# A change to a kernel

A Trainium2 kernel in raw Bass. Each change is traced through the code before it is run; then its result is given, and at the end why.

## The inputs

From the reference program:

~~~python
kernel_name = 'mk_adj_resnorm_d2_adj_r2_0b7c56'
~~~

The reference program's inputs, by name, type and shape:

~~~text
x: float32 [64, 128, 128]
adj: int32 [64, 128, 128]
nodemask: float32 [64, 128]
L0_gnn_W_fwd: float32 [128, 128]
L0_gnn_W_bwd: float32 [128, 128]
L0_gnn_W_loop: float32 [128, 128]
L0_gnn_Wg_fwd: float32 [128, 128]
L0_gnn_Wg_bwd: float32 [128, 128]
L0_gnn_Wg_loop: float32 [128, 128]
L0_gnn_b_fwd: float32 [39, 128]
L0_gnn_b_bwd: float32 [39, 128]
L0_gnn_b_loop: float32 [1, 128]
L0_gnn_bg_fwd: float32 [39, 128]
L0_gnn_bg_bwd: float32 [39, 128]
L0_gnn_bg_loop: float32 [1, 128]
L1_gnn_W: float32 [128, 128]
L1_gnn_a: float32 [256]
~~~

## The kernel

This version passes the check below.

~~~python
import concourse.bass as bass
from concourse import mybir
from contextlib import ExitStack
F32 = mybir.dt.float32
BF16 = mybir.dt.bfloat16
I32 = mybir.dt.int32
ALU = mybir.AluOpType
ACT = mybir.ActivationFunctionType
X_AXIS = mybir.AxisListType.X
B, N, D = 64, 128, 128
G = 4
GROUPS = B // G
RING = 4
AGES = 5
RELATIONS = 39
EPS = 1e-5
SLOPE = 0.2
MASKED = -2.0 ** 126
FLOOR = -1e30
WARM_PRODUCTS = (7, 3)
PARTS = 3
TERMS = PARTS * G * 2
class Group:
    def __init__(self, quad, offset, live=True):
        self.quad, self.offset, self.live = quad, offset, live
        self.slot = offset % RING
        self.half = offset % 2
        self.done = RING * quad + offset + 1
        self.loads = 16 * (quad + offset // RING + 1)
        self.stores = 16 * (2 * quad + offset // 2 + 2)
    def back(self, n):
        return Group(self.quad, self.offset - n)
def steps(engine, quad0, body, after_first=None):
    def step(quad, j, k):
        groups = []
        for age in range(AGES):
            live = k is None or 0 <= k - age < GROUPS
            groups.append(Group(quad, j - age, live))
        body(*groups)
    for k in range(RING):
        step(quad0, k, k)
        if k == 0 and after_first:
            after_first()
    with engine.Fori(quad0 + 1, quad0 + GROUPS // RING) as quad:
        for j in range(RING):
            step(quad, j, None)
    for j in range(AGES - 1):
        step(quad0 + GROUPS // RING, j, GROUPS + j)
def wait_reuse(engine, semaphore, count):
    if not isinstance(count, int) or count > 0:
        engine.wait_ge(semaphore, count)
def gnn_kernel(nc, x_both, adj, loop_weights, loop_biases, w_dir, wT_dir, wgT_dir, rel_bias, att_weights,
               selectors, out):
    extra_dram = nc.dram_tensor("relation_messages", [N, B, D], F32, kind="Internal").ap()
    ctx = ExitStack()
    with ctx:
        def sb(name, shape, dt=F32):
            return ctx.enter_context(nc.sbuf_tensor(name, shape, dt))
        def sem(name):
            return ctx.enter_context(nc.semaphore(name))
        x_sb = sb("x_sb", [128, RING, 2, G, 128])
        adj_sb = sb("adj_sb", [N, RING, G, N], I32)
        extra_sb = sb("extra_sb", [N, RING, G, D])
        gate_sb = sb("gate_sb", [N, 2, G, D])
        vals_sb = sb("vals_sb", [N, 2, G, D])
        one_sb = sb("one_sb", [N, 2, G, N])
        zero_sb = sb("zero_sb", [N, RING, G, N], BF16)
        sum_sb = sb("sum_sb", [N, 2, G, D])
        y_sb = sb("y_sb", [N, RING, G, D])
        stats1 = sb("stats1", [N, 2, G, 6])
        mv1 = sb("mv1", [N, 2, G, 2])
        norm1 = sb("norm1", [N, RING, 2, G])
        yT_sb = sb("yT_sb", [D, 2, G, N])
        wh_sb = sb("wh_sb", [N, RING, G, D + 2])
        parts_sb = sb("parts_sb", [N, 2, PARTS, G, 2], BF16)
        rest_sb = sb("rest_sb", [N, 2, G, 2])
        rows_sb = sb("rows_sb", [TERMS, 2, N], BF16)
        slope_sb = sb("slope_sb", [N, 2, G, N])
        logit_sb = sb("logit_sb", [N, 2, G, N])
        rowmax = sb("rowmax", [N, 2, G])
        negmax = sb("negmax", [N, 2, G])
        e_sb = sb("e_sb", [N, 2, G, N])
        rowsum = sb("rowsum", [N, 2, G])
        safesum = sb("safesum", [N, 2, G])
        y_scale = sb("y_scale", [N, 2, G])
        eT_sb = sb("eT_sb", [N, 2, G, N])
        z_sb = sb("z_sb", [N, 2, G, D])
        stats2 = sb("stats2", [N, 2, G, 6])
        mv2 = sb("mv2", [N, 2, G, 2])
        norm2 = sb("norm2", [N, 2, 5, G])
        out_sb = sb("out_sb", [N, 2, G, D])
        adj_over = sb("adj_over", [N, 2, G, N])
        adj_sum = sb("adj_sum", [N, 2])
        adj_total = sb("adj_total", [N, 1])
        adj_high = sb("adj_high", [N, 1])
        flag_sb = sb("flag_sb", [1, 1], I32)
        ident_bf = sb("ident_bf", [128, 128], BF16)
        masked_ident = sb("masked_ident", [128, 128], BF16)
        sel_f = sb("sel_f", [TERMS, 2, G, N])
        sel = sb("sel", [TERMS, 2, G, N], BF16)
        ones_f = sb("ones_f", [128, 1])
        ones_bf = sb("ones_bf", [128, 128], BF16)
        zeros_f = sb("zeros_f", [128, 128])
        zero_cols = sb("zero_cols", [N, G, 2])
        neg_one = sb("neg_one", [N, 1])
        act_warm = sb("act_warm", [N, 1])
        neg_half = sb("neg_half", [N, G])
        eps_sb = sb("eps_sb", [N, G])
        loop_in = sb("loop_in", [D, 3 * D])
        whg = sb("whg", [D, 2 * D])
        att_in = sb("att_in", [D, 4 * D + 4])
        w1u = sb("w1u", [D, D + 2])
        wdir_sb = sb("wdir_sb", [D, 2, D])
        wgTdir_sb = sb("wgTdir_sb", [D, 2, D])
        whg_dir = sb("whg_dir", [D, 2, 2 * D])
        bias_in = sb("bias_in", [128, 2 * D])
        bias_rest = sb("bias_rest", [128, 2 * D])
        bias_part = sb("bias_part", [128, PARTS, 2 * D], BF16)
        bias_bf = sb("bias_bf", [128, 2 * D], BF16)
        rel_adj = sb("rel_adj", [N, N], I32)
        rel_xT = sb("rel_xT", [D, N])
        rel_adjf = sb("rel_adjf", [N, N])
        rel_adjT = sb("rel_adjT", [N, N])
        rel_hg = sb("rel_hg", [N, 2, 2 * D])
        rel_rows = sb("rel_rows", [N, 2, 2 * D])
        rel_pre = sb("rel_pre", [N, 2, 2 * D])
        rel_gate = sb("rel_gate", [N, 2, D])
        rel_mask = sb("rel_mask", [N, 2, N])
        rel_vals = sb("rel_vals", [N, 2, D])
        rel_id = sb("rel_id", [N, 1])
        rel_out = sb("rel_out", [N, D])
        w_sb, wgT_sb, wT_sb = (loop_in[:, i * D:(i + 1) * D] for i in range(3))
        ident, centre_sb, watt_sb = (att_in[:, i * D:(i + 1) * D] for i in range(3))
        a_sb = att_in[:, 3 * D:3 * D + 2]
        w1u_raw = att_in[:, 3 * D + 2:4 * D + 4]
        def bank(name, free=(512,), dt=F32):
            return ctx.enter_context(nc.psum_tensor(name, [128, *free], dt))
        ps_t0 = bank("ps_t0", (G, 128))
        ps_t1 = bank("ps_t1", (G, 128))
        ps_hg = [bank(f"ps_hg{i}", (2, 256)) for i in range(2)]
        ps_o = bank("ps_o", (G, 128))
        ps_w0 = bank("ps_w0")
        ps_w1 = bank("ps_w1")
        ps_m = bank("ps_m", (G, 128))
        wh_ps = [t[:, 0:2 * (D + 2)].rearrange("p (b d) -> p b d", b=2) for t in (ps_w0, ps_w1)]
        rows_ps = ps_w0[0:TERMS, 384:448].bitcast(BF16)
        logit_ps = ps_w1[:, :].rearrange("p (b d) -> p b d", b=G)
        s_x = [sem(f"x_in{i}") for i in range(RING)]
        s_adj = [sem(f"adj_in{i}") for i in range(RING)]
        s_extra = [sem(f"extra_in{i}") for i in range(RING)]
        s_stored = [sem(f"stored{i}") for i in range(2)]
        s_w0, s_w1 = sem("loop_weights_in"), sem("loop_biases_in")
        s_w2, s_w3 = sem("attention_weights_in"), sem("selectors_in")
        names = ("hg_ready0 hg_ready1 gate_ready0 gate_ready1 vals0_ready vals_ready one_ready zero_ready over_ready total_ready "
                 "o_ready sum_ready y_ready stats1_ready mv1_ready var1_ready rstd1_ready "
                 "yT_ready yT_copied wh_ready0 wh_ready1 wh_copied hi_ready rest_ready mid_ready parts_ready "
                 "rows_ready rows_copied logit_ready slope_ready lrelu_ready rowmax_ready negmax_ready e_ready eT_ready "
                 "eT_copied m_ready safesum_ready y_scale_ready square_ready eps_ready z_ready stats2_ready mv2_ready negmean2_ready var2_ready "
                 "rstd2_ready out_ready")
        s = {name: sem(name) for name in names.split()}
        s_const = sem("constants_ready")
        s_setup_pe = sem("setup_products")
        s_setup_dve = sem("setup_copies")
        s_flag = sem("flag_steps")
        s_dir_in, s_dir_pe, s_dir_dve = sem("dir_weights_in"), sem("dir_products"), sem("dir_copies")
        s_rel_in, s_rel_rows, s_rel_store = sem("rel_in"), sem("rel_rows_in"), sem("rel_stored")
        s_rel_pe, s_rel_dve, s_rel_act = sem("rel_products"), sem("rel_vector"), sem("rel_gates")
        REL_PE = RELATIONS + 5
        REL_DVE = 4 * RELATIONS + 4
        LOOP_COPIES = 8
        block = ctx.enter_context(nc.Block())
        @block.sync
        def _(sp):
            QUADS = GROUPS // RING
            def load(g, first):
                wait_reuse(sp, s["vals_ready"], g.back(RING).done)
                wait_reuse(sp, s["y_ready"], g.back(RING).done)
                wait_reuse(sp, s["zero_ready"], g.back(RING).done)
                wait_reuse(sp, s["one_ready"], g.back(RING).done)
                wait_reuse(sp, s["over_ready"], g.back(RING).done)
                at = RING * (g.quad - first) + g.offset
                sp.dma_start(x_sb[:, g.slot].rearrange("p t b n -> p (t b n)"), x_both[:, bass.ds(at, 1), :])\
                    .then_inc(s_x[g.slot], 16)
                sp.dma_start(adj_sb[:, g.slot], adj[:, bass.ds(at * G, G), :]).then_inc(s_adj[g.slot], 16)
                if first:
                    sp.dma_start(extra_sb[:, g.slot], extra_dram[:, bass.ds(at * G, G), :])\
                        .then_inc(s_extra[g.slot], 16)
            def store(g, first):
                at = RING * (g.quad - first) + g.offset
                sp.wait_ge(s["out_ready"], g.done)
                sp.dma_start(out[:, bass.ds(at * G, G), :], out_sb[:, g.half]).then_inc(s_stored[g.half], 16)
            def run(first):
                load(Group(first, 0), first)
                load(Group(first, 1), first)
                for j in range(RING):
                    load(Group(first, j + 2), first)
                with sp.Fori(first + 1, first + QUADS - 1) as quad:
                    for j in range(RING):
                        load(Group(quad, j + 2), first)
                        store(Group(quad, j - RING), first)
                last = first + QUADS - 1
                for j in range(RING):
                    if j < 2:
                        load(Group(last, j + 2), first)
                    store(Group(last, j - RING), first)
                for j in range(RING):
                    store(Group(last, j), first)
                end = Group(last, RING - 1)
                for g in (end.back(1), end):
                    sp.wait_ge(s_stored[g.half], g.stores)
            for half in s_stored:
                sp.sem_inc(half, 16)
            sp.dma_start(loop_in[:, :], loop_weights).then_inc(s_w0, 16)
            run(0)
            sp.wait_ge(s_flag, 4)
            some = sp.value_load(flag_sb[0:1, 0:1], min_val=0, max_val=N)
            with sp.If(some > 0):
                sp.dma_start(wdir_sb[:, :, :], w_dir).then_inc(s_dir_in, 16)
                sp.dma_start(wgTdir_sb[:, :, :], wgT_dir).then_inc(s_dir_in, 16)
                sp.dma_start(whg_dir[:, :, 0:D], wT_dir).then_inc(s_dir_in, 16)
                with sp.Fori(0, B) as b:
                    group, graph = b // G, b % G
                    wait_reuse(sp, s_rel_store, 16 * b)
                    sp.dma_start(rel_xT[:, :], x_both[:, bass.ds(group, 1), bass.ds(graph * N + G * D, N)])\
                        .then_inc(s_rel_in, 16)
                    sp.dma_start(rel_adj[:, :], adj[:, bass.ds(b, 1), :]).then_inc(s_rel_in, 16)
                    with sp.Fori(0, RELATIONS) as r:
                        sp.wait_ge(s_rel_act, RELATIONS * b + r)
                        sp.wait_ge(s_rel_pe, REL_PE * b + r + 4)
                        sp.dma_start(rel_rows[:, :, :].rearrange("p a d -> p (a d)"),
                                     rel_bias[bass.ds(r, 1), :].broadcast_to([128, 4 * D]))\
                            .then_inc(s_rel_rows, 16)
                    sp.wait_ge(s_rel_dve, REL_DVE * (b + 1))
                    sp.dma_start(extra_dram[:, bass.ds(b, 1), :], rel_out[:, :]).then_inc(s_rel_store, 16)
                sp.wait_ge(s_rel_store, 16 * B)
                run(QUADS)
        @block.tensor
        def _(pe):
            def warm(products):
                for _ in range(products):
                    nc.tensor.matmul(ps_m[:, :, :], ones_bf[:, :], ones_bf[:, :].unsqueeze(1).broadcast_to([128, G, 128]),
                                     start=True, stop=True)
            pe.wait_ge(s_const, 4)
            warm(WARM_PRODUCTS[0])
            pe.wait_ge(s_w0, 16)
            nc.tensor.matmul(ps_o[:, 0, :], w_sb, wgT_sb, start=True, stop=True).then_inc(s_setup_pe, 1)
            warm(WARM_PRODUCTS[1])
            pe.wait_ge(s_w2, 16)
            nc.tensor.matmul(ps_m[:, 0, 0:2], watt_sb, a_sb, start=True, stop=True).then_inc(s_setup_pe, 1)
            pe.wait_ge(s_setup_dve, LOOP_COPIES)
            def attention_weights():
                pe.wait_ge(s_setup_dve, LOOP_COPIES + 2)
                nc.tensor.matmul(ps_m[:, 1:3, :].rearrange("p a b -> p (a b)")[:, 0:D + 2], centre_sb, w1u_raw,
                                 start=True, stop=True).then_inc(s_setup_pe, 1)
            both_biases = bias_bf[0:96, :].unsqueeze(1).broadcast_to([96, 2, 2 * D])
            def h_g(a, p):
                nc.tensor.matmul(ps_hg[p][:, :, :], ones_bf[0:96, :], both_biases, start=True, stop=False)
                for i in range(2):
                    last = nc.tensor.matmul(ps_hg[p][:, i, :], x_sb[:, a.slot, 1, 2 * p + i, :], whg[:, :],
                                            start=False, stop=(i == 1))
                last.then_inc(s[f"hg_ready{p}"], 1)
            def body(a, b, c, d, e):
                if a.live:
                    pe.wait_ge(s_x[a.slot], a.loads)
                    wait_reuse(pe, s["vals0_ready"], b.done)
                    h_g(a, 0)
                if b.live:
                    pe.wait_ge(s["one_ready"], b.done)
                    pe.wait_ge(s["vals_ready"], b.done)
                    wait_reuse(pe, s["y_ready"], c.done)
                    for i in range(G):
                        last = nc.tensor.matmul(ps_o[:, i, :], one_sb[:, b.half, i, :], vals_sb[:, b.half, i, :],
                                                start=True, stop=True)
                    last.then_inc(s["o_ready"], 1)
                if a.live and not d.live:
                    h_g(a, 1)
                if c.live:
                    pe.wait_ge(s["parts_ready"], c.done)
                    pe.wait_ge(s["wh_copied"], c.done)
                    nc.tensor.transpose(rows_ps, parts_sb[:, c.half].rearrange("n p b t -> n (p b t)"),
                                        ident_bf[:, :]).then_inc(s["rows_ready"], 1)
                if d.live:
                    pe.wait_ge(s["e_ready"], d.done)
                    wait_reuse(pe, s["eT_copied"], e.done)
                    for i in range(G):
                        last = nc.tensor.transpose(ps_t1[:, i, :], e_sb[:, d.half, i, :], ident)
                    last.then_inc(s["eT_ready"], 1)
                if c.live:
                    pe.wait_ge(s["zero_ready"], c.done)
                    pe.wait_ge(s["rows_copied"], c.done)
                    nc.tensor.matmul(logit_ps, masked_ident[:, :], zero_sb[:, c.slot], start=True, stop=False)
                    nc.tensor.matmul(logit_ps, rows_sb[:, c.half, :], sel[:, 0], start=False, stop=False)
                    for i in range(G):
                        last = nc.tensor.matmul(logit_ps[:, i, :], sel[:, 1, i, :], rows_sb[:, c.half, :],
                                                start=False, stop=(i == G - 1))
                    last.then_inc(s["logit_ready"], 1)
                if b.live:
                    pe.wait_ge(s["y_ready"], b.done)
                    wait_reuse(pe, s["yT_copied"], c.done)
                    for i in range(G):
                        last = nc.tensor.transpose(ps_t0[:, i, :], y_sb[:, b.slot, i, :], ident)
                    last.then_inc(s["yT_ready"], 1)
                if d.live:
                    pe.wait_ge(s["eT_copied"], d.done)
                    wait_reuse(pe, s["z_ready"], e.done)
                    for i in range(G):
                        last = nc.tensor.matmul(ps_m[:, i, :], eT_sb[:, d.half, i, :], wh_sb[:, d.slot, i, 0:D],
                                                start=True, stop=True)
                    last.then_inc(s["m_ready"], 1)
                if b.live:
                    pe.wait_ge(s["yT_copied"], b.done)
                    wait_reuse(pe, s["rows_copied"], c.done)
                    for p in range(2):
                        if p == 1:
                            wait_reuse(pe, s["lrelu_ready"], c.done)
                        for i in range(2):
                            last = nc.tensor.matmul(wh_ps[p][:, i, :], yT_sb[:, b.half, 2 * p + i, :], w1u[:, :],
                                                    start=True, stop=True)
                        last.then_inc(s[f"wh_ready{p}"], 1)
                if a.live and d.live:
                    h_g(a, 1)
            steps(pe, 0, body, attention_weights)
            pe.wait_ge(s_flag, 2)
            pe.wait_ge(s["yT_copied"], GROUPS)
            nc.tensor.matmul(ps_t0[0:1, 0, 0:1], adj_high[:, :], ones_f[:, :], start=True, stop=True)\
                .then_inc(s_flag, 1)
            pe.wait_ge(s_flag, 4)
            some = pe.value_load(flag_sb[0:1, 0:1], min_val=0, max_val=N)
            with pe.If(some > 0):
                pe.wait_ge(s_dir_in, 48)
                for i in range(2):
                    last = nc.tensor.matmul(ps_o[:, i, :], wdir_sb[:, i, :], wgTdir_sb[:, i, :], start=True, stop=True)
                last.then_inc(s_dir_pe, 1)
                pe.wait_ge(s_dir_dve, 1)
                with pe.Fori(0, B) as b:
                    pe.wait_ge(s_rel_in, 32 * b + 32)
                    pe.wait_ge(s_rel_dve, REL_DVE * b + 1)
                    nc.tensor.transpose(ps_t1[:, 0, :], rel_adjf[:, :], ident).then_inc(s_rel_pe, 1)
                    for i in range(2):
                        nc.tensor.matmul(ps_hg[i][:, 0, :], rel_xT[:, :], whg_dir[:, i, :], start=True, stop=True)\
                            .then_inc(s_rel_pe, 1)
                    nc.tensor.matmul(ps_o[:, 0, :], zeros_f[:, :], zeros_f[:, :], start=True, stop=False)\
                        .then_inc(s_rel_pe, 1)
                    with pe.Fori(0, RELATIONS) as r:
                        pe.wait_ge(s_rel_dve, REL_DVE * b + 4 * r + 7)
                        nc.tensor.matmul(ps_o[:, 0, :], rel_mask[:, 0, :], rel_vals[:, 0, :], start=False, stop=False)
                        nc.tensor.matmul(ps_o[:, 0, :], rel_mask[:, 1, :], rel_vals[:, 1, :], start=False, stop=False)\
                            .then_inc(s_rel_pe, 1)
                    nc.tensor.matmul(ps_o[:, 0, :], zeros_f[:, :], zeros_f[:, :], start=False, stop=True)\
                        .then_inc(s_rel_pe, 1)
                    pe.wait_ge(s_rel_dve, REL_DVE * (b + 1))
                steps(pe, GROUPS // RING, body)
        @block.scalar
        def _(act):
            act.dma_start(bias_in[:, :], loop_biases.broadcast_to([128, 2 * D])).then_inc(s_w1, 16)
            act.dma_start(att_in[:, 0:4 * D + 2], att_weights).then_inc(s_w2, 16)
            act.dma_start(sel_f[:, :, :, :], selectors.rearrange("r (c b n) -> r c b n", c=2, b=G)).then_inc(s_w3, 16)
            act.wait_ge(s_const, 4)
            nc.scalar.activation(act_warm[:, :], neg_one[:, :], ACT.Tanh, scale=0.5)
            def gates(a, p):
                act.wait_ge(s[f"hg_ready{p}"], a.done)
                nc.scalar.activation(gate_sb[:, a.half, 2 * p:2 * p + 2, :], ps_hg[p][:, :, D:2 * D],
                                     ACT.Tanh, scale=0.5).then_inc(s[f"gate_ready{p}"], 1)
            def body(a, b, c, d, e):
                if d.live:
                    act.wait_ge(s["negmax_ready"], d.done)
                    for i in range(G):
                        last = nc.scalar.activation(e_sb[:, d.half, i, :], logit_sb[:, d.half, i, :], ACT.Exp,
                                                    bias=negmax[:, d.half, i:i + 1],
                                                    accum_out=rowsum[:, d.half, i:i + 1])
                    last.then_inc(s["e_ready"], 1)
                if c.live:
                    act.wait_ge(s["rows_ready"], c.done)
                    wait_reuse(act, s["logit_ready"], e.done)
                    nc.scalar.copy(rows_sb[:, c.half, :], rows_ps).then_inc(s["rows_copied"], 1)
                if a.live:
                    wait_reuse(act, s["vals_ready"], c.done)
                    gates(a, 0)
                if d.live:
                    act.wait_ge(s["eT_ready"], d.done)
                    nc.scalar.copy(eT_sb[:, d.half], ps_t1[:, :, :]).then_inc(s["eT_copied"], 1)
                if c.live:
                    act.wait_ge(s["logit_ready"], c.done)
                    wait_reuse(act, s["lrelu_ready"], e.done)
                    nc.scalar.mul(slope_sb[:, c.half], logit_ps, SLOPE).then_inc(s["slope_ready"], 1)
                if b.live:
                    act.wait_ge(s["yT_ready"], b.done)
                    wait_reuse(act, s["wh_ready1"], b.back(2).done)
                    nc.scalar.copy(yT_sb[:, b.half], ps_t0[:, :, :]).then_inc(s["yT_copied"], 1)
                if a.live:
                    if not d.live:
                        gates(a, 1)
                    act.wait_ge(s_adj[a.slot], a.loads)
                    wait_reuse(act, s["total_ready"], c.done)
                    nc.scalar.activation(adj_over[:, a.half], adj_sb[:, a.slot], ACT.Relu, bias=neg_one[:, :],
                                         accum_out=adj_sum[:, a.half:a.half + 1]).then_inc(s["over_ready"], 1)
                if b.live:
                    act.wait_ge(s["rstd1_ready"], b.done)
                    for i in range(G):
                        if i % 2 == 0:
                            act.wait_ge(s[f"wh_ready{i // 2}"], b.done)
                        last = nc.scalar.mul(wh_sb[:, b.slot, i, :], wh_ps[i // 2][:, i % 2, :],
                                             norm1[:, b.slot, 1, i:i + 1])
                    last.then_inc(s["wh_copied"], 1)
                if a.live and d.live:
                    gates(a, 1)
            steps(act, 0, body)
            act.wait_ge(s_flag, 4)
            some = act.value_load(flag_sb[0:1, 0:1], min_val=0, max_val=N)
            with act.If(some > 0):
                with act.Fori(0, B) as b:
                    with act.Fori(0, RELATIONS) as r:
                        act.wait_ge(s_rel_dve, REL_DVE * b + 4 * r + 5)
                        nc.scalar.activation(rel_gate[:, :, :], rel_pre[:, :, D:2 * D], ACT.Tanh, scale=0.5)\
                            .then_inc(s_rel_act, 1)
                steps(act, GROUPS // RING, body)
        @block.vector
        def _(dve):
            nc.vector.memset(bias_bf[:, :], 0.0).then_inc(s_const, 1)
            nc.vector.memset(ones_bf[:, :], 1.0).then_inc(s_const, 1)
            nc.vector.memset(neg_one[:, :], -1.0).then_inc(s_const, 1)
            dve.wait_ge(s_w1, 16)
            nc.vector.tensor_scalar(bias_in[:, 0:D], bias_in[:, 0:D], 0.5, None, ALU.mult).then_inc(s_setup_dve, 1)
            dve.wait_ge(s_setup_dve, 1)
            nc.vector.tensor_copy(bias_part[:, 0, :], bias_in[:, :]).then_inc(s_setup_dve, 1)
            dve.wait_ge(s_setup_dve, 2)
            nc.vector.tensor_tensor(bias_rest[:, :], bias_in[:, :], bias_part[:, 0, :], ALU.subtract)\
                .then_inc(s_setup_dve, 1)
            dve.wait_ge(s_setup_dve, 3)
            nc.vector.tensor_copy(bias_part[:, 1, :], bias_rest[:, :]).then_inc(s_setup_dve, 1)
            dve.wait_ge(s_setup_dve, 4)
            nc.vector.tensor_tensor(bias_part[:, 2, :], bias_rest[:, :], bias_part[:, 1, :], ALU.subtract)\
                .then_inc(s_setup_dve, 1)
            dve.wait_ge(s_setup_dve, 5)
            dve.wait_ge(s_const, 4)
            for part in range(PARTS):
                row = 32 * part
                last = nc.vector.tensor_copy(bias_bf[row:row + 1, :], bias_part[row:row + 1, part, :])
            last.then_inc(s_setup_dve, 1)
            dve.wait_ge(s_w0, 16)
            nc.vector.tensor_scalar(whg[:, 0:D], wT_sb, 0.5, None, ALU.mult).then_inc(s_setup_dve, 1)
            dve.wait_ge(s_setup_pe, 1)
            nc.vector.tensor_copy(whg[:, D:2 * D], ps_o[:, 0, :]).then_inc(s_setup_dve, 1)
            dve.wait_ge(s_w2, 16)
            nc.vector.tensor_copy(ident_bf[:, :], ident)
            nc.vector.tensor_scalar(masked_ident[:, :], ident, MASKED, None, ALU.mult)
            dve.wait_ge(s_w3, 16)
            nc.vector.tensor_copy(sel[:, :, :, :], sel_f[:, :, :, :]).then_inc(s_setup_dve, 1)
            dve.wait_ge(s_setup_pe, 2)
            nc.vector.tensor_copy(w1u_raw[:, D:D + 2], ps_m[:, 0, 0:2]).then_inc(s_setup_dve, 1)
            def attention_weights():
                dve.wait_ge(s_setup_pe, 3)
                nc.vector.tensor_copy(w1u[:, :], ps_m[:, 1:3, :].rearrange("p a b -> p (a b)")[:, 0:D + 2])\
                    .then_inc(s_setup_dve, 1)
            def values(a, p):
                dve.wait_ge(s[f"gate_ready{p}"], a.done)
                return nc.vector.scalar_tensor_tensor(
                    vals_sb[:, a.half, 2 * p:2 * p + 2, :], gate_sb[:, a.half, 2 * p:2 * p + 2, :], 1.0,
                    ps_hg[p][:, :, 0:D], ALU.add, ALU.mult)
            def body(a, b, c, d, e, extra=False):
                if a.live:
                    dve.wait_ge(s_adj[a.slot], a.loads)
                    wait_reuse(dve, s["o_ready"], c.done)
                    nc.vector.tensor_scalar(one_sb[:, a.half], adj_sb[:, a.slot], 1, None, ALU.is_equal)\
                        .then_inc(s["one_ready"], 1)
                    wait_reuse(dve, s["logit_ready"], a.back(RING).done)
                    nc.vector.tensor_scalar(zero_sb[:, a.slot], adj_sb[:, a.slot], 0, None, ALU.is_equal)\
                        .then_inc(s["zero_ready"], 1)
                if e.live:
                    dve.wait_ge(s_const, 4)
                    dve.wait_ge(s["stats2_ready"], e.done)
                    for i in range(G):
                        last = nc.vector.bn_aggr(mv2[:, e.half, i, :], stats2[:, e.half, i, :])
                    last.then_inc(s["mv2_ready"], 1)
                if b.live:
                    dve.wait_ge(s["o_ready"], b.done)
                    messages = ps_o[:, :, :]
                    if extra:
                        dve.wait_ge(s_extra[b.slot], b.loads - 16 * (GROUPS // RING))
                        nc.vector.tensor_tensor(sum_sb[:, b.half], ps_o[:, :, :], extra_sb[:, b.slot], ALU.add)\
                            .then_inc(s["sum_ready"], 1)
                        dve.wait_ge(s["sum_ready"], b.done - GROUPS)
                        messages = sum_sb[:, b.half]
                    nc.vector.scalar_tensor_tensor(y_sb[:, b.slot], messages, 0.0, x_sb[:, b.slot, 0], ALU.max, ALU.add)\
                        .then_inc(s["y_ready"], 1)
                if b.live:
                    dve.wait_ge(s["y_ready"], b.done)
                    for i in range(G):
                        last = nc.vector.bn_stats(stats1[:, b.half, i, :], y_sb[:, b.slot, i, :])
                    last.then_inc(s["stats1_ready"], 1)
                if a.live:
                    values(a, 0).then_inc(s["vals0_ready"], 1)
                if b.live:
                    dve.wait_ge(s_const, 4)
                    dve.wait_ge(s["stats1_ready"], b.done)
                    for i in range(G):
                        last = nc.vector.bn_aggr(mv1[:, b.half, i, :], stats1[:, b.half, i, :])
                    last.then_inc(s["mv1_ready"], 1)
                if c.live:
                    dve.wait_ge(s["slope_ready"], c.done)
                    wait_reuse(dve, s["e_ready"], e.done)
                    nc.vector.tensor_tensor(logit_sb[:, c.half], logit_ps, slope_sb[:, c.half], ALU.max)\
                        .then_inc(s["lrelu_ready"], 1)
                if d.live:
                    dve.wait_ge(s["e_ready"], d.done)
                    if not c.live:
                        dve.wait_ge(s["square_ready"], d.back(2).done)
                    nc.vector.tensor_scalar(safesum[:, d.half, :], rowsum[:, d.half, :], 0.5, None, ALU.max)\
                        .then_inc(s["safesum_ready"], 1)
                if c.live:
                    dve.wait_ge(s["lrelu_ready"], c.done)
                    nc.vector.tensor_reduce(rowmax[:, c.half, :], logit_sb[:, c.half], X_AXIS, ALU.max)\
                        .then_inc(s["rowmax_ready"], 1)
                if d.live:
                    dve.wait_ge(s["safesum_ready"], d.done)
                    dve.wait_ge(s["rstd1_ready"], d.done)
                    nc.vector.tensor_tensor(y_scale[:, d.half, :], safesum[:, d.half, :], norm1[:, d.slot, 1, :], ALU.mult)\
                        .then_inc(s["y_scale_ready"], 1)
                if c.live:
                    dve.wait_ge(s["rowmax_ready"], c.done)
                    nc.vector.tensor_scalar(negmax[:, c.half, :], rowmax[:, c.half, :], FLOOR, -1.0,
                                            ALU.max, ALU.mult).then_inc(s["negmax_ready"], 1)
                if d.live:
                    dve.wait_ge(s["y_scale_ready"], d.done)
                    dve.wait_ge(s["m_ready"], d.done)
                    if not c.live:
                        dve.wait_ge(s["out_ready"], d.back(2).done)
                    for i in range(G):
                        last = nc.vector.scalar_tensor_tensor(z_sb[:, d.half, i, :], y_sb[:, d.slot, i, :],
                                                              y_scale[:, d.half, i:i + 1], ps_m[:, i, :],
                                                              ALU.mult, ALU.add)
                    last.then_inc(s["z_ready"], 1)
                if a.live:
                    values(a, 1).then_inc(s["vals_ready"], 1)
                if d.live:
                    dve.wait_ge(s["z_ready"], d.done)
                    for i in range(G):
                        last = nc.vector.bn_stats(stats2[:, d.half, i, :], z_sb[:, d.half, i, :])
                    last.then_inc(s["stats2_ready"], 1)
            steps(dve, 0, body, attention_weights)
            dve.wait_ge(s["total_ready"], GROUPS)
            nc.vector.memset(ones_f[:, :], 1.0).then_inc(s_flag, 1)
            nc.vector.tensor_scalar(adj_high[:, :], adj_total[:, :], 0.0, None, ALU.is_gt).then_inc(s_flag, 1)
            dve.wait_ge(s_flag, 3)
            nc.vector.tensor_copy(flag_sb[:, :], ps_t0[0:1, 0, 0:1]).then_inc(s_flag, 1)
            dve.wait_ge(s_flag, 4)
            some = dve.value_load(flag_sb[0:1, 0:1], min_val=0, max_val=N)
            with dve.If(some > 0):
                nc.vector.memset(zeros_f[:, :], 0.0)
                dve.wait_ge(s_dir_pe, 1)
                nc.vector.tensor_copy(whg_dir[:, :, D:2 * D], ps_o[:, 0:2, :]).then_inc(s_dir_dve, 1)
                with dve.Fori(0, B) as b:
                    dve.wait_ge(s_rel_in, 32 * b + 32)
                    nc.vector.tensor_copy(rel_adjf[:, :], rel_adj[:, :]).then_inc(s_rel_dve, 1)
                    dve.wait_ge(s_rel_pe, REL_PE * b + 3)
                    nc.vector.tensor_copy(rel_adjT[:, :], ps_t1[:, 0, :])
                    nc.vector.tensor_copy(rel_hg[:, 0, :], ps_hg[0][:, 0, :])
                    nc.vector.tensor_copy(rel_hg[:, 1, :], ps_hg[1][:, 0, :]).then_inc(s_rel_dve, 1)
                    nc.vector.memset(rel_id[:, :], 1.0).then_inc(s_rel_dve, 1)
                    with dve.Fori(0, RELATIONS) as r:
                        dve.wait_ge(s_rel_dve, REL_DVE * b + 4 * r + 3)
                        nc.vector.tensor_scalar(rel_id[:, :], rel_id[:, :], 1.0, None, ALU.add).then_inc(s_rel_dve, 1)
                        dve.wait_ge(s_rel_rows, 16 * (RELATIONS * b + r) + 16)
                        nc.vector.tensor_tensor(rel_pre[:, :, :], rel_hg[:, :, :], rel_rows[:, :, :], ALU.add)\
                            .then_inc(s_rel_dve, 1)
                        dve.wait_ge(s_rel_dve, REL_DVE * b + 4 * r + 5)
                        dve.wait_ge(s_rel_pe, REL_PE * b + r + 4)
                        nc.vector.tensor_scalar(rel_mask[:, 0, :], rel_adjT[:, :], rel_id[:, :], 0.5,
                                                ALU.is_equal, ALU.mult)
                        nc.vector.tensor_scalar(rel_mask[:, 1, :], rel_adjf[:, :], rel_id[:, :], 0.5,
                                                ALU.is_equal, ALU.mult).then_inc(s_rel_dve, 1)
                        dve.wait_ge(s_rel_act, RELATIONS * b + r + 1)
                        nc.vector.scalar_tensor_tensor(rel_vals[:, :, :], rel_gate[:, :, :], 1.0,
                                                       rel_pre[:, :, 0:D], ALU.add, ALU.mult).then_inc(s_rel_dve, 1)
                    dve.wait_ge(s_rel_pe, REL_PE * (b + 1))
                    wait_reuse(dve, s_rel_store, 16 * b)
                    nc.vector.tensor_copy(rel_out[:, :], ps_o[:, 0, :]).then_inc(s_rel_dve, 1)
                def body_extra(a, b, c, d, e):
                    body(a, b, c, d, e, extra=True)
                steps(dve, GROUPS // RING, body_extra)
        @block.gpsimd
        def _(pool):
            nc.gpsimd.memset(neg_half[:, :], -0.5)
            nc.gpsimd.memset(zero_cols[:, :, :], 0.0)
            nc.gpsimd.memset(adj_total[:, :], 0.0)
            nc.gpsimd.memset(eps_sb[:, :], EPS).then_inc(s_const, 1)
            pool.wait_ge(s_const, 4)
            def body(a, b, c, d, e):
                if c.live:
                    e_cols = wh_sb[:, c.slot, :, D:D + 2]
                    pool.wait_ge(s["wh_copied"], c.done)
                    wait_reuse(pool, s["rows_ready"], e.done)
                    nc.gpsimd.tensor_tensor(parts_sb[:, c.half, 0], e_cols, zero_cols[:, :, :], ALU.add)\
                        .then_inc(s["hi_ready"], 1)
                    pool.wait_ge(s["hi_ready"], c.done)
                    nc.gpsimd.tensor_tensor(rest_sb[:, c.half], e_cols, parts_sb[:, c.half, 0], ALU.subtract)\
                        .then_inc(s["rest_ready"], 1)
                    pool.wait_ge(s["rest_ready"], c.done)
                    nc.gpsimd.tensor_tensor(parts_sb[:, c.half, 1], rest_sb[:, c.half], zero_cols[:, :, :], ALU.add)\
                        .then_inc(s["mid_ready"], 1)
                    pool.wait_ge(s["mid_ready"], c.done)
                    nc.gpsimd.tensor_tensor(parts_sb[:, c.half, 2], rest_sb[:, c.half], parts_sb[:, c.half, 1],
                                            ALU.subtract).then_inc(s["parts_ready"], 1)
                if e.live:
                    pool.wait_ge(s_stored[e.half], e.back(2).stores)
                    pool.wait_ge(s["safesum_ready"], e.done)
                    nc.gpsimd.tensor_tensor(norm2[:, e.half, 0, :], safesum[:, e.half, :], safesum[:, e.half, :], ALU.mult)\
                        .then_inc(s["square_ready"], 1)
                    pool.wait_ge(s["square_ready"], e.done)
                    nc.gpsimd.tensor_tensor(norm2[:, e.half, 1, :], norm2[:, e.half, 0, :], eps_sb[:, :], ALU.mult)\
                        .then_inc(s["eps_ready"], 1)
                    pool.wait_ge(s["eps_ready"], e.done)
                    pool.wait_ge(s["mv2_ready"], e.done)
                    nc.gpsimd.tensor_tensor(norm2[:, e.half, 3, :], mv2[:, e.half, :, 1], norm2[:, e.half, 1, :], ALU.add)\
                        .then_inc(s["var2_ready"], 1)
                    nc.gpsimd.tensor_scalar(norm2[:, e.half, 2, :], mv2[:, e.half, :, 0], -1.0, 1.0, ALU.mult, ALU.mult)\
                        .then_inc(s["negmean2_ready"], 1)
                    pool.wait_ge(s["var2_ready"], e.done)
                    nc.gpsimd.tensor_tensor(norm2[:, e.half, 4, :], norm2[:, e.half, 3, :], neg_half[:, :], ALU.pow)\
                        .then_inc(s["rstd2_ready"], 1)
                if b.live:
                    pool.wait_ge(s["mv1_ready"], b.done)
                    nc.gpsimd.tensor_tensor(norm1[:, b.slot, 0, :], mv1[:, b.half, :, 1], eps_sb[:, :], ALU.add)\
                        .then_inc(s["var1_ready"], 1)
                    pool.wait_ge(s["var1_ready"], b.done)
                    nc.gpsimd.tensor_tensor(norm1[:, b.slot, 1, :], norm1[:, b.slot, 0, :], neg_half[:, :], ALU.pow)\
                        .then_inc(s["rstd1_ready"], 1)
                if a.live:
                    pool.wait_ge(s["over_ready"], a.done)
                    wait_reuse(pool, s["total_ready"], b.done)
                    nc.gpsimd.tensor_tensor(adj_total[:, :], adj_total[:, :], adj_sum[:, a.half:a.half + 1], ALU.add)\
                        .then_inc(s["total_ready"], 1)
                if e.live:
                    pool.wait_ge(s_const, 4)
                    pool.wait_ge(s["rstd2_ready"], e.done)
                    pool.wait_ge(s["negmean2_ready"], e.done)
                    for i in range(G):
                        last = nc.gpsimd.tensor_scalar(out_sb[:, e.half, i, :], z_sb[:, e.half, i, :],
                                                       norm2[:, e.half, 2, i:i + 1], norm2[:, e.half, 4, i:i + 1],
                                                       ALU.add, ALU.mult)
                    last.then_inc(s["out_ready"], 1)
            steps(pool, 0, body)
            pool.wait_ge(s_flag, 4)
            some = pool.value_load(flag_sb[0:1, 0:1], min_val=0, max_val=N)
            with pool.If(some > 0):
                steps(pool, GROUPS // RING, body)
def kernel(x, adj, nodemask, L0_gnn_W_fwd, L0_gnn_W_bwd, L0_gnn_W_loop, L0_gnn_Wg_fwd, L0_gnn_Wg_bwd,
           L0_gnn_Wg_loop, L0_gnn_b_fwd, L0_gnn_b_bwd, L0_gnn_b_loop, L0_gnn_bg_fwd, L0_gnn_bg_bwd,
           L0_gnn_bg_loop, L1_gnn_W, L1_gnn_a):
    import numpy as np
    import concourse.bacc as bacc
    from concourse.bass_utils import run_bass_kernel_spmd
    selectors = np.zeros((PARTS, G, 2, 2, G, N), np.float32)
    for b in range(G):
        for which in range(2):
            selectors[:, b, which, which, b, :] = 1.0
    grouped = np.asarray(x).reshape(GROUPS, G, N, D)
    x_both = np.stack([grouped.transpose(2, 0, 1, 3), grouped.transpose(3, 0, 1, 2)], axis=2)
    identity = np.eye(D, dtype=np.float32)
    def beside(*parts):
        return np.concatenate([np.asarray(t) for t in parts], axis=1)
    def stacked(fwd, bwd):
        return np.stack([np.asarray(fwd), np.asarray(bwd)], axis=1)
    arrays = {
        "x_both": x_both.reshape(128, GROUPS, 2 * G * 128), "adj": np.asarray(adj).transpose(1, 0, 2),
        "loop_weights": beside(L0_gnn_W_loop, np.asarray(L0_gnn_Wg_loop).T, np.asarray(L0_gnn_W_loop).T),
        "loop_biases": beside(L0_gnn_b_loop, L0_gnn_bg_loop),
        "w_dir": stacked(L0_gnn_W_fwd, L0_gnn_W_bwd),
        "wT_dir": stacked(np.asarray(L0_gnn_W_fwd).T, np.asarray(L0_gnn_W_bwd).T),
        "wgT_dir": stacked(np.asarray(L0_gnn_Wg_fwd).T, np.asarray(L0_gnn_Wg_bwd).T),
        "rel_bias": beside(L0_gnn_b_fwd, L0_gnn_bg_fwd, L0_gnn_b_bwd, L0_gnn_bg_bwd),
        "att_weights": beside(identity, identity - np.float32(1.0 / D), L1_gnn_W, np.asarray(L1_gnn_a).reshape(2, D).T,
                              np.asarray(L1_gnn_W).T),
        "selectors": selectors.reshape(TERMS, 2 * G * N),
    }
    arrays = {name: np.ascontiguousarray(a) for name, a in arrays.items()}
    nc = bacc.Bacc("TRN2", target_bir_lowering=False, num_devices=1)
    ins = [nc.dram_tensor(name, a.shape, mybir.dt.from_np(a.dtype), kind="ExternalInput").ap()
           for name, a in arrays.items()]
    out = nc.dram_tensor("out", (N, B, D), F32, kind="ExternalOutput").ap()
    gnn_kernel(nc, *ins, out)
    r = run_bass_kernel_spmd(nc, [arrays], core_ids=[0])
    return np.ascontiguousarray(r.results[0]["out"].transpose(1, 0, 2))
~~~

## The check

Each version is built for the chip and then run in the instruction-level simulator with its race detector on. The run must end, and the outputs must be finite and agree with the reference within bounds. A version can fail by a data race, a semaphore race, a deadlock, NaN or inf, wrong values, a read of memory that it has not written, or a refusal by the build. The simulator fills memory that was never written with NaN and refuses most reads of bytes that still belong to an earlier tile.

## Change 1, to the kernel above

~~~diff
--- before.py
+++ after.py
@@ -586,21 +586,6 @@
             nc.gpsimd.memset(eps_sb[:, :], EPS).then_inc(s_const, 1)
             pool.wait_ge(s_const, 4)
             def body(a, b, c, d, e):
-                if c.live:
-                    e_cols = wh_sb[:, c.slot, :, D:D + 2]
-                    pool.wait_ge(s["wh_copied"], c.done)
-                    wait_reuse(pool, s["rows_ready"], e.done)
-                    nc.gpsimd.tensor_tensor(parts_sb[:, c.half, 0], e_cols, zero_cols[:, :, :], ALU.add)\
-                        .then_inc(s["hi_ready"], 1)
-                    pool.wait_ge(s["hi_ready"], c.done)
-                    nc.gpsimd.tensor_tensor(rest_sb[:, c.half], e_cols, parts_sb[:, c.half, 0], ALU.subtract)\
-                        .then_inc(s["rest_ready"], 1)
-                    pool.wait_ge(s["rest_ready"], c.done)
-                    nc.gpsimd.tensor_tensor(parts_sb[:, c.half, 1], rest_sb[:, c.half], zero_cols[:, :, :], ALU.add)\
-                        .then_inc(s["mid_ready"], 1)
-                    pool.wait_ge(s["mid_ready"], c.done)
-                    nc.gpsimd.tensor_tensor(parts_sb[:, c.half, 2], rest_sb[:, c.half], parts_sb[:, c.half, 1],
-                                            ALU.subtract).then_inc(s["parts_ready"], 1)
                 if e.live:
                     pool.wait_ge(s_stored[e.half], e.back(2).stores)
                     pool.wait_ge(s["safesum_ready"], e.done)
@@ -634,7 +619,27 @@
                     pool.wait_ge(s_const, 4)
                     pool.wait_ge(s["rstd2_ready"], e.done)
                     pool.wait_ge(s["negmean2_ready"], e.done)
-                    for i in range(G):
+                    for i in range(1):
+                        nc.gpsimd.tensor_scalar(out_sb[:, e.half, i, :], z_sb[:, e.half, i, :],
+                                                       norm2[:, e.half, 2, i:i + 1], norm2[:, e.half, 4, i:i + 1],
+                                                       ALU.add, ALU.mult)
+                if b.live:
+                    e_cols = wh_sb[:, b.slot, :, D:D + 2]
+                    pool.wait_ge(s["wh_copied"], b.done)
+                    wait_reuse(pool, s["rows_ready"], d.done)
+                    nc.gpsimd.tensor_tensor(parts_sb[:, b.half, 0], e_cols, zero_cols[:, :, :], ALU.add)\
+                        .then_inc(s["hi_ready"], 1)
+                    pool.wait_ge(s["hi_ready"], b.done)
+                    nc.gpsimd.tensor_tensor(rest_sb[:, b.half], e_cols, parts_sb[:, b.half, 0], ALU.subtract)\
+                        .then_inc(s["rest_ready"], 1)
+                    pool.wait_ge(s["rest_ready"], b.done)
+                    nc.gpsimd.tensor_tensor(parts_sb[:, b.half, 1], rest_sb[:, b.half], zero_cols[:, :, :], ALU.add)\
+                        .then_inc(s["mid_ready"], 1)
+                    pool.wait_ge(s["mid_ready"], b.done)
+                    nc.gpsimd.tensor_tensor(parts_sb[:, b.half, 2], rest_sb[:, b.half], parts_sb[:, b.half, 1],
+                                            ALU.subtract).then_inc(s["parts_ready"], 1)
+                if e.live:
+                    for i in range(1, G):
                         last = nc.gpsimd.tensor_scalar(out_sb[:, e.half, i, :], z_sb[:, e.half, i, :],
                                                        norm2[:, e.half, 2, i:i + 1], norm2[:, e.half, 4, i:i + 1],
                                                        ALU.add, ALU.mult)
~~~

### Trace

1. The diff in order.
 - Hunk 1 removes the Pool block that opened step k for group c (k-2). It read `wh_sb[:, c.slot, :, D:D+2]` and wrote `parts_sb[:, c.half]` and `rest_sb`. Its waits were `wh_copied >= c.done`, `rows_ready >= e.done`, and its own hi/rest/mid semaphores.
 - Hunk 2 cuts the output loop of group e after i=0, with no increment there. The parts block follows for group b (k-1), waiting on `wh_copied >= b.done` and `rows_ready >= d.done`. Outputs i=1..3 come next, with `out_ready` on i=3. No shape, bank or buffer changes.

2. Numbering. In step k, a=k, b=k-1, c=k-2, d=k-3, e=k-4, and `done` = group+1. Old Pool order for step k: parts(k-2), norm2(k-4), norm1(k-1), total(k), out(k-4) i=0..3. New order: norm2(k-4), norm1(k-1), total(k), out(k-4) i=0, parts(k-1), out(k-4) i=1..3.

3. Are the counts of the moved block right? At k=1, b=0: `wh_copied >= 1`, and `rows_ready >= -1` is skipped. At k=3, b=2 in half 0: `rows_ready >= 1`, which is the transpose of group 0, the previous user of half 0. At k=10, b=9 in half 1: `rows_ready >= 8`, which covers group 7, also half 1. `parts_ready` is incremented once per group, 16 times a pass, so PE's `parts_ready >= c.done` still names the right group. `rest_sb` is written and read only by Pool, under the hi/rest/mid waits. The reuse of `parts_sb` is covered by `rows_ready`.

4. Can the earlier position deadlock? Pool in step k now blocks on `wh_copied(k-1)`, which ACT issues late in step k. ACT needs `rstd1_ready(k-1)`, which Pool issued earlier in the same step, and `wh_ready0/1(k-1)`. PE needs `yT_copied(k-1)`, `rows_copied(k-2)` and `lrelu_ready(k-2)`. The first comes from ACT after `yT_ready`. The second needs `parts_ready(k-2)`, produced in Pool's step k-1. The third needs `slope_ready(k-2)` from ACT. ACT's `over_ready(k)` waits only for `total_ready(k-2)`.
 None of these needs `out_ready(k-4)`. Its waiters are SP's store and DVE's drain wait. SP issues load(k+2) before store(k-4), and that load needs `vals_ready`, `y_ready` and the others for group k-2, none of which depends on this output. No cycle is found at k=1, 4 or 10.

5. Drain. At k=16, b=15 is live and parts(15) is made. At k=17, c=15 is live and PE transposes it; b=16 is dead, so Pool only does output 13. At k=18, c is dead and DVE waits for `out_ready >= d.back(2).done`, with d=15, so group 13 must be out, which happened in step 17. That closes with no hang.

6. Which orderings did the old position supply? Parts(k-2) used to stand in step k, after all of out(k-5) from step k-1. So `parts_ready(k-2)` also told PE that Pool had passed out(k-5). Now parts(k-2) is made in step k-1, between out(k-5) i=0 and i=1..3. Who leaned on that?

7. `z_sb` has two halves. DVE in step k writes `z_sb[:, d.half, i, :]` for group k-3. The previous content of that half is group k-5, read by Pool's `out_sb` operations in step k-1. The line `dve.wait_ge(s["out_ready"], d.back(2).done)` stands only under `if not c.live`. With c live, the order must come through other waits.

8. Old chain at k=5 (d=2, half 0, earlier reader group 0): out(0) in Pool step 4, then parts(3) in Pool step 5, then PE's `parts_ready >= 4`, then later in PE's queue `m_ready(2)`, then DVE's `dve.wait_ge(s["m_ready"], d.done)`, then z(2). That ordered every read of group 0 before the write.

9. New chain at k=5: parts(3) is in Pool step 4 after out(0) i=0 and before out(0) i=1..3. `parts_ready = 4` therefore proves only that i=0 has been passed. The reads of `z_sb[:, 0, 1..3, :]` stand behind that increment.

10. Does another wait before z(2) cover them? 
 - DVE waits at k=5: `s_adj` for group 5, `o_ready` 3 and 5, `logit_ready` 2, `stats2_ready` 2 and its other own counts, the setup count `s_const` 4, `gate_ready0` 6, `slope_ready` 4, `e_ready` 2 and 3, `rstd1_ready` 3, `m_ready` 3.
 - `rstd1_ready` 3 is from Pool step 3. 
 - ACT reaches slope(3) having passed `rstd1_ready` 4 in step 4, which precedes out(0) in Pool's queue, and `total_ready` 3 from step 4. 
 - PE waits on no Pool semaphore except `parts_ready`. 
 - SP's load of group 5 precedes store(0) in its queue (`load(Group(quad, j + 2))` for quad 1, j=0 is group 6, and only then store(0)). Its own waits name no Pool increment.
 So nothing orders out(0) i=1..3 before z(2) i=1..3.

11. A middle step agrees. At k=10, z(7) writes half 1 while out(5) i=1..3 from step 9 may still be pending; `parts_ready >= 9` was issued before them. Queue position on Pool gives DVE no guarantee; the Trainium skill's overview states that engines synchronize only through semaphores. Three Pool operations are short, so wrong data may not appear, yet the accesses stay unordered.

12. Does `safesum` suffer likewise? Pool's square(k-5) stands in step k-1 before parts(k-2), and DVE's safesum(k-3) follows `slope_ready(k-2)`, hence `logit_ready`, hence `parts_ready(k-2)`. That is still closed. `out_sb` reuse is closed by `s_stored` at the head of the e block. Readers of `norm2` and `mv2`: the norm2 ones are on Pool itself and closed by the same `s_stored` wait at the head of the e block, and the mv2 reads precede parts in step k-1 as well.

13. Weighing. Operands, counts and progress hold. The lost order is on `z_sb`, first at k=5 and then in every steady step with c live: a write-after-read between DVE and Pool for slices 1..3. The run should be stopped by the race detector there, before any value comparison. The forecast is a data race.

Verdict before the run: it fails with a data race (chance of passing: 5 in 100).

### Result

The version failed with a data race.

~~~text
RaceCondition: Single-core race (core 0)
WRITE(z_sb) without proper synchronization with prior op READ(z_sb) which is Pool instruction #46, but this WRITE is only synchronized with Pool instructions through #45.
Prior Instruction I-3199 :  PL TensorScalarPtr out=[dt.float32@out_sb_set+128:[[1024, 128], [1, 128]]] in=[dt.float32@z_sb_set+128:[[1024, 128], [1, 128]], dt.float32@norm2_set+9:[[40, 128], [1, 1]], dt.float32@norm2_set+17:[[40, 128], [1, 1]]] op0=AluOpType.add reverse0=False op1=AluOpType.mult reverse1=False apply_transpose=False is_tensor_scalar_addr=False is_scalar_tensor_tensor=False is_tensor_tensor_scan=False negate_second_output=False 
Current Instruction I-2307 : DVE TensorScalarPtr out=[dt.float32@z_sb_set+128:[[1024, 128], [1, 128]]] in=[dt.float32@y_sb_set+1152:[[2048, 128], [1, 128]], dt.float32@y_scale_set+1:[[8, 128], [1, 1]], dt.float32@ps_m_set+128:[[512, 128], [1, 128]]] op0=AluOpType.mult reverse0=False op1=AluOpType.add reverse1=False apply_transpose=False is_tensor_scalar_addr=False is_scalar_tensor_tensor=True is_tensor_tensor_scan=False negate_second_output=False 
~~~

## Trying a fix

Steps 8 to 10 found this fault: the message's `Prior Instruction I-3199` is Pool's output i=1 (offset +128), #46, now behind the `parts_ready` increment, while `I-2307` is DVE's z write i=1, ordered only through #45. DVE needs `out_ready` in live steps too.

~~~diff
--- before.py
+++ after.py
@@ -524,6 +524,5 @@
                     dve.wait_ge(s["y_scale_ready"], d.done)
                     dve.wait_ge(s["m_ready"], d.done)
-                    if not c.live:
-                        dve.wait_ge(s["out_ready"], d.back(2).done)
+                    wait_reuse(dve, s["out_ready"], d.back(2).done)
                     for i in range(G):
                         last = nc.vector.scalar_tensor_tensor(z_sb[:, d.half, i, :], y_sb[:, d.slot, i, :],
~~~

The wait for group k-5 is met only after Pool's output i=3, so all four reads of the `z_sb` half precede the write. Those outputs follow parts(k-2) with no further wait, and DVE already needs parts(k-2) through `slope_ready`, so no cycle arises. `wait_reuse` drops the count -1 at k=3. The register count is 0 at k=4, which should pass at once and is the small new risk. In the second pass the counts start at 15. Chance of passing: 93 in 100.

The patched version passed the check.

The pass confirms that `out_ready`, waited on in steady steps as well, orders the four `z_sb` reads before the write, and that the counts -1 and 0 do no harm. It cures the fault and keeps the whole change. The one wait stands before all four writes, so each slice waits for output `i=3`, which is more than slices 0 to 2 need. It does not show whether the second pass under `some > 0` was entered; the patched version was not run on a chip.

## Why change 1 failed

The deciding rule is a page of the Trainium skill, its architecture overview: engines run in parallel and synchronize only through semaphores, and unsynced access to the same memory is a real hazard. Before the change all four outputs of a group stood ahead of the next `parts_ready` increment in Pool's queue, which protected the two halves of `z_sb`. On a chip an early DVE write would corrupt an output; how often is not run.

The trace in hindsight. Steps 6 to 10 decided it, and step 9 matches the message's slice exactly.

Step 10, "`o_ready` 3 and 5": at k=5 `c.done` is 4, so 4 and 5. Its "PE waits on no Pool semaphore except `parts_ready`" omits the setup wait `pe.wait_ge(s_const, 4)`, which Pool's `eps_sb` memset increments; that one is too early to order anything here.

Step 4 says that ACT's `over_ready(k)` "waits only for `total_ready(k-2)`"; the code also has `act.wait_ge(s_adj[a.slot], a.loads)`, which depends on SP's load of group k and not on the output of group k-4. Step 5's "Pool only does output 13" leaves out the `norm2` work of group 13, which stands before that output in the same step.

Step 12, "the mv2 reads precede parts in step k-1 as well", is true of group k-5, but the pair that matters is one step older: DVE's `bn_aggr` of step k replaces group k-6, whose Pool reads are in step k-2, before parts(k-3). The conclusion stands.

The failing run did not test the absence of deadlock argued in steps 4 and 5. The patched version keeps the moved block and ran to its end with one more wait on DVE, which bears that argument out for the code that was run.

To carry over. When a block whose increment feeds other engines moves earlier in its queue, list the operations that used to precede that increment and now follow it, and check each buffer they read or write for a conflicting access on another engine whose only ordering ran through that semaphore.
